# A change to a kernel

A Trainium2 kernel in Tile for eight cores. Each change is traced through the code before it is run; then its result is given, and at the end why.

## The inputs

From the reference program:

~~~python
kernel_name = 'mk_seq_postln_d1_jaxref_r8_66d5f3'
~~~

The reference program's inputs, by name, type and shape, before any split over the cores:

~~~text
L0_attn_x: bfloat16 [2, 2048, 128]
L0_attn_ln_gamma: bfloat16 [128]
L0_attn_ln_beta: bfloat16 [128]
L0_attn_in_proj_w: bfloat16 [512, 128]
L0_attn_conv_w: bfloat16 [256, 1, 4]
L0_attn_conv_b: bfloat16 [256]
L0_attn_x_proj_w: bfloat16 [96, 256]
L0_attn_dt_proj_w: bfloat16 [256, 64]
L0_attn_dt_proj_b: bfloat16 [256]
L0_attn_A_log: bfloat16 [256, 16]
L0_attn_D: bfloat16 [256]
L0_attn_out_proj_w: bfloat16 [128, 256]
L0_ffn_Wg: bfloat16 [128, 8]
L0_ffn_bg: bfloat16 [8]
L0_ffn_W1: bfloat16 [8, 128, 512]
L0_ffn_b1: bfloat16 [8, 512]
L0_ffn_W2: bfloat16 [8, 512, 128]
L0_ffn_b2: bfloat16 [8, 128]
~~~

## The kernel

This version passes the check below.

~~~python
import numpy as np
import ml_dtypes
import concourse.bass as bass
import concourse.tile as tile
from concourse import mybir
F32 = mybir.dt.float32
BF = mybir.dt.bfloat16
HF = mybir.dt.float16
ACTF = mybir.ActivationFunctionType
ALU = mybir.AluOpType
ALL8 = [list(range(8))]
def input_shard_spec():
    return {"L0_attn_x": ("core_a", None, None)}
def _tables():
    un = np.zeros((128, 4, 2, 128))
    red = np.zeros((128, 4, 2, 128))
    for b in range(2):
        for c in range(4):
            for h in range(2):
                for a in range(16):
                    for nh in range(2):
                        src = b * 64 + c * 16 + a
                        dst = nh * 64 + b * 32 + h * 16 + a
                        un[src, c, h, dst] = 1
                        red[dst, c, h, src] = 1
    first = np.zeros((128, 512))
    first[:, 0:128] = np.eye(128)
    first[:, 128:256] = 2 * np.eye(128)
    first[:, 256:320] = np.vstack([np.eye(64), np.eye(64)])
    first[:, 384:512] = np.eye(128, k=-1)
    first[0, 384:511] -= 1
    bf = ml_dtypes.bfloat16
    return first.astype(bf), un.reshape(128, 1024).astype(bf), red.reshape(128, 1024).astype(bf)
def kernel(tc, ins, outs):
    nc = tc.nc
    I = {k.replace("L0_attn_", "").replace("L0_ffn_", "f_"): v for k, v in ins.items()}
    I = {k: v[tuple(slice(None) for _ in v.shape)] for k, v in I.items()}
    out = outs[0][:, :, :]
    first_np, un_np, red_np = _tables()
    t_first = nc.inline_tensor(first_np, name="t_first")
    t_un = nc.inline_tensor(un_np, name="t_un")
    t_red = nc.inline_tensor(red_np, name="t_red")
    t_mask = nc.inline_tensor(np.array([[0.0], [1.0], [1.0], [1.0]], np.float32), name="t_mask")
    pid = nc.sync.partition_id()
    c = pid % 4
    from contextlib import ExitStack
    with ExitStack() as st:
        W = st.enter_context(tc.tile_pool(name="w", bufs=1))
        S = st.enter_context(tc.tile_pool(name="s", bufs=1))
        R = st.enter_context(tc.tile_pool(name="r", bufs=2))
        D = st.enter_context(tc.tile_pool(name="dr", bufs=1, space=bass.MemoryType.DRAM))
        PA = st.enter_context(tc.tile_pool(name="pa", bufs=2, space=bass.MemoryType.PSUM))
        PB = st.enter_context(tc.tile_pool(name="pb", bufs=2, space=bass.MemoryType.PSUM))
        PC = st.enter_context(tc.tile_pool(name="pc", bufs=1, space=bass.MemoryType.PSUM))
        PD = st.enter_context(tc.tile_pool(name="pd", bufs=2, space=bass.MemoryType.PSUM))
        PE_ = st.enter_context(tc.tile_pool(name="pe", bufs=1, space=bass.MemoryType.PSUM))
        xt = S.tile([128, 4, 128], BF, name="xt")
        xh = S.tile([12, 128], BF, name="xh")
        tab = W.tile([128, 512], BF, name="tab")
        w1p = W.tile([128, 8, 512], HF, name="w1p")
        pre = W.tile([128, 2], F32, name="pre")
        eps6 = W.tile([128, 1], F32, name="eps6")
        identb, id2, redA, shift = tab[:, 0:128], tab[:, 128:256], tab[:, 256:384], tab[:, 384:512]
        win = W.tile([128, 2, 2, 128], BF, name="win")
        cw = W.tile([128, 2, 4], BF, name="cw")
        vec = W.tile([128, 8], BF, name="vec")
        xpw = W.tile([96, 256], BF, name="xpw")
        dtw = W.tile([128, 2, 64], BF, name="dtw")
        opw = W.tile([128, 256], BF, name="opw")
        alog = W.tile([128, 8], BF, name="alog")
        unw = W.tile([128, 8, 128], BF, name="unw")
        redw = W.tile([128, 8, 128], BF, name="redw")
        maskt = W.tile([128, 1], F32, name="maskt")
        w1 = W.tile([128, 8, 512], BF, name="w1")
        w2 = W.tile([128, 8, 4, 128], BF, name="w2")
        b2 = W.tile([128, 8, 128], BF, name="b2")
        wg = W.tile([128, 8], BF, name="wg")
        wgf = W.tile([128, 8], F32, name="wgf")
        warm = W.tile([128, 512], BF, name="warm")
        identh = W.tile([128, 128], HF, name="identh")
        identf = W.tile([128, 128], F32, name="identf")
        xperm = W.tile([96, 96], BF, name="xperm")
        vecf = W.tile([128, 8], F32, name="vecf")
        ones_b = W.tile([128, 128], BF, name="ones_b")
        nhalf = W.tile([128, 8], F32, name="nhalf")
        dg = W.tile([128, 8, 128], BF, name="dg")
        wz = W.tile([128, 2, 128], HF, name="wz")
        xpt = W.tile([128, 2, 96], BF, name="xpt")
        dtt = W.tile([64, 2, 128], BF, name="dtt")
        owt = W.tile([128, 2, 128], BF, name="owt")
        A = W.tile([128, 8], F32, name="A")
        st6 = S.tile([128, 5, 6], F32, name="st6")
        mv = S.tile([128, 5, 2], F32, name="mv")
        rstd = S.tile([128, 5], F32, name="rstd")
        hT = S.tile([128, 4, 131], HF, name="hT")
        uc = S.tile([128, 2, 4, 128], HF, name="uc")
        sz = S.tile([128, 2, 4, 128], BF, name="sz")
        xd = S.tile([96, 512], HF, name="xd")
        dd = S.tile([128, 4, 2, 2, 128], BF, name="dd")
        uD = S.tile([128, 2, 4, 128], BF, name="uD")
        NA = 3
        ab = [S.tile([128, 8, 514], F32, name=f"ab{i}") for i in range(NA)]
        dbb = [S.tile([128, 8, 514], BF, name=f"dbb{i}") for i in range(2)]
        hsb = [S.tile([128, 8, 514], BF, name=f"hsb{i}") for i in range(2)]
        bcb = [S.tile([128, 2, 8, 512], HF, name=f"bcb{i}") for i in range(2)]
        zt = ab[2][:, 0:2, 2:514]
        xn = bcb[1][:, 0, 0:2, :].rearrange("p j t -> p (j t)")[:, 0:640].rearrange("p (k t) -> p k t", k=5)
        wconv = bcb[1][:, 1, 0:2, :].rearrange("p h (k d) -> p h k d", k=4)
        rc = [S.tile([128, 2, 2, 128], BF, name=f"rc{k}") for k in range(4)]
        bcd = [D.tile([32, 8, 128], HF, name=f"bcd{k}") for k in range(4)]
        yr = [S.tile([128, 256], BF, name=f"yr{k}") for k in range(4)]
        ev = [D.tile([8, 128, 128], BF, name=f"ev{k}") for k in range(4)]
        x1e = S.tile([128, 4, 129], F32, name="x1e")
        x1 = x1e[:, :, 0:128]
        x1T = S.tile([128, 4, 128], HF, name="x1T")
        acc = S.tile([128, 4, 128], F32, name="acc")
        wgt = S.tile([128, 4, 8], F32, name="wgt")
        fo = S.tile([128, 4, 128], BF, name="fo")
        shared = [t[:] for t in rc + bcd + yr + ev]
        EN = mybir.EngineType
        with tc.collective(replica_groups=ALL8, shared_outs=shared, sems=16) as cc, tc.manual_schedule(
            engines={EN.Pool, EN.DVE, EN.Activation, EN.PE, EN.SP}
        ):
            sm = cc.sems
            x = I["x"]
            ap = bass.AP
            nc.scalar.dma_start(out=cw[:], in_=I["conv_w"].rearrange("(h p) o k -> p h (o k)", p=128))
            nc.scalar.dma_start(out=tab[:], in_=t_first[:, :])
            nc.scalar.dma_start(out=win[:].rearrange("p q h m -> p (q h) m"), in_=I["in_proj_w"].rearrange("(g p) m -> p g m", p=128))
            v0 = x[0, bass.ds(c * 128, 128), :]
            nc.sync.dma_start(
                out=xt[:], in_=ap(v0.tensor, v0.offset, [[128, 128], [512 * 128, 4], [1, 128]], runtime_checks=v0.runtime_checks)
            )
            vh = x[0, bass.ds(c * 128 + 509, 3), :]
            nc.sync.dma_start(
                out=xh[3:12, :], in_=ap(vh.tensor, vh.offset, [[512 * 128, 3], [128, 3], [1, 128]], runtime_checks=vh.runtime_checks)
            )
            nc.sync.dma_start(out=xh[0:3, :], in_=x[0, bass.ds((c * 128 + 2045) % 2048, 3), :])
            nc.scalar.dma_start(out=xpw[:], in_=I["x_proj_w"][:, :])
            nc.scalar.dma_start(out=dtw[:], in_=I["dt_proj_w"].rearrange("(h p) m -> p h m", p=128))
            for i, nm in enumerate(["ln_gamma", "ln_beta"]):
                nc.gpsimd.dma_start(out=vec[:, i : i + 1], in_=I[nm].unsqueeze(1))
            for i, nm in enumerate(["conv_b", "dt_proj_b", "D"]):
                nc.gpsimd.dma_start(out=vec[:, 2 + 2 * i : 4 + 2 * i], in_=I[nm].rearrange("(h p) -> p h", p=128))
            nc.sync.dma_start(out=maskt[:], in_=t_mask[bass.ds(c, 1), :].to_broadcast([128, 1]))
            w2v = I["f_W2"].rearrange("e (q h) d -> h e q d", h=128)
            nc.sync.dma_start(out=unw[:].rearrange("p a b -> p (a b)"), in_=t_un[:, :])
            nc.sync.dma_start(out=w1[:], in_=I["f_W1"].rearrange("e d h -> d e h"))
            nc.sync.dma_start(out=w2[:, 0:4], in_=w2v[:, 0:4])
            for nh in range(2):
                for b in range(2):
                    va = I["A_log"][bass.ds(pid * 16, 16), nh * 8 : nh * 8 + 8]
                    nc.sync.dma_start(
                        out=alog[nh * 64 + b * 32 : nh * 64 + b * 32 + 32, :],
                        in_=ap(va.tensor, va.offset, [[128 * 16, 2], [16, 16], [1, 8]], runtime_checks=va.runtime_checks),
                    )
            nc.scalar.dma_start(out=opw[:], in_=I["out_proj_w"][:, :])
            nc.vector.memset(warm[:], 0.0)
            scr = [PD.tile([128, 512], F32, name="pd")[:]]
            def keep(n):
                for _ in range(n):
                    nc.tensor.matmul(scr[0], warm[:, 0:128], warm[:, 0 : scr[0].shape[-1]], start=scr[0].shape[-1] == 512, stop=scr[0].shape[-1] == 512, skip_group_check=True)
            keep(10)
            nc.gpsimd.memset(nhalf[:], -0.5)
            nc.gpsimd.memset(eps6[:], 1e-6)
            nc.scalar.activation(pre[:, 0:1], warm[:, 0:1], ACTF.Sqrt)
            nc.gpsimd.tensor_copy(vecf[:], vec[:])
            for t in ab:
                nc.gpsimd.memset(t[:, :, 0:2], 0.0)
            for t in dbb:
                nc.gpsimd.memset(t[:, :, 0:2], 0.0)
            nc.gpsimd.memset(ones_b[:], 1.0)
            nc.gpsimd.memset(x1e[:, :, 128:129], 1.0)
            nc.gpsimd.memset(b2[:], 0.0)
            nc.gpsimd.dma_start(out=w1p[127:128], in_=I["f_b1"].unsqueeze(0))
            nc.gpsimd.dma_start(out=wgf[127:128], in_=I["f_bg"].unsqueeze(0))
            nc.vector.tensor_copy(identh[:], identb)
            nc.vector.tensor_copy(identf[:], identb)
            nc.vector.tensor_copy(xperm[:, 0:64], identb[0:96, 0:64])
            nc.vector.tensor_copy(
                xperm[:, 64:96].rearrange("p (n q j) -> p n q j", n=2, q=2),
                identb[0:96, 64:96].rearrange("p (q n j) -> p n q j", n=2, q=2),
            )
            nc.vector.memset(mv[:, 4, :], 1.0)
            nc.vector.tensor_tensor(
                out=dg[:],
                in0=identb.unsqueeze(1).to_broadcast([128, 8, 128]),
                in1=cw[:].rearrange("p h k -> p (h k)").unsqueeze(2).to_broadcast([128, 8, 128]),
                op=ALU.mult,
            )
            for h in range(2):
                ps = PA.tile([128, 4, 128], F32, name="ps")
                nc.tensor.matmul(ps[:], win[:, 0, h, :], dg[:, 4 * h : 4 * h + 4, :], start=True, stop=True)
                if h == 0:
                    nc.scalar.copy(wconv[:, h], ps[:])
            pw_ = PC.tile([128, 4, 128], F32, name="py")
            for h in range(2):
                nc.tensor.matmul(pw_[:, h, :], win[:, 1, h, :], identb, start=True, stop=True)
            for k in range(4):
                nc.vector.bn_stats(st6[:, k, :], xt[:, k, :])
            nc.vector.bn_stats(st6[0:12, 4, :], xh[:])
            for k in range(4):
                nc.vector.bn_aggr(mv[:, k, :], st6[:, k, :])
            nc.vector.bn_aggr(mv[0:12, 4, :], st6[0:12, 4, :])
            nc.scalar.activation(rstd[:], mv[:, :, 1], ACTF.Sqrt, bias=eps6[:, 0:1])
            nc.scalar.copy(wconv[:, 1], ps[:])
            nc.vector.tensor_copy(wz[:], pw_[:, 0:2, :])
            nc.vector.reciprocal(rstd[:], rstd[:])
            pe1 = PE_.tile([128, 4, 128], F32, name="pe")
            for h in range(2):
                nc.tensor.matmul(pe1[:, h, 0:96], xpw[:, h * 128 : h * 128 + 128], xperm[0:96, 0:96], start=True, stop=True)
                nc.tensor.matmul(pe1[0:64, 2 + h, :], dtw[:, h, :], identb, start=True, stop=True)
            for h in range(2):
                nc.tensor.matmul(pw_[:, 2 + h, :], opw[:, h * 128 : h * 128 + 128], identb, start=True, stop=True)
            nc.scalar.copy(xpt[:], pe1[:, 0:2, 0:96])
            nc.scalar.copy(dtt[:], pe1[0:64, 2:4, :])
            nc.scalar.activation(pre[:, 1:2], warm[:, 0:1], ACTF.Silu)
            keep(4)
            for k in range(4):
                nc.vector.tensor_scalar(xn[:, k, :], xt[:, k, :], mv[:, k, 0:1], rstd[:, k : k + 1], ALU.subtract, ALU.mult)
            nc.vector.tensor_scalar(xn[0:12, 4, :], xh[:], mv[0:12, 4, 0:1], rstd[0:12, 4:5], ALU.subtract, ALU.mult)
            nc.vector.tensor_scalar_mul(owt[:], pw_[:, 2:4, :], 0.5)
            ps = PD.tile([128, 4, 128], F32, name="pd")
            for k in range(4):
                nc.tensor.matmul(ps[:, k, :], xn[:, k, :], identh[:], start=True, stop=True)
            ps2 = PE_.tile([128, 512], F32, name="pe")
            nc.tensor.matmul(ps2[:, 0:12], xn[0:12, 4, :], identh[0:12, 0:12], start=True, stop=True)
            keep(4)
            nc.vector.tensor_scalar(hT[:, 0:2, 3:131], ps[:, 0:2], vecf[:, 0:1], vecf[:, 1:2], ALU.mult, ALU.add)
            nc.scalar.activation(hT[:, 2:4, 3:131], ps[:, 2:4], ACTF.Identity, bias=vecf[:, 1:2], scale=vecf[:, 0:1])
            nc.vector.tensor_scalar(
                hT[:, :, 0:3], ps2[:, 0:12].rearrange("p (k t) -> p k t", k=4), vecf[:, 0:1], vecf[:, 1:2], ALU.mult, ALU.add
            )
            nc.vector.tensor_scalar_mul(hT[:, 0, 0:3], hT[:, 0, 0:3], maskt[:, 0:1])
            pz = [PC.tile([128, 512], F32, name="py"), PE_.tile([128, 512], F32, name="pe")]
            px = PD.tile([128, 512], F32, name="pd")
            n0 = n1 = 0
            def send_bc(k):
                return cc.remote_dma_broadcast_einops(
                    bcd[k][:], xd[64:96, k * 128 : k * 128 + 128], remote_sem=sm[k], repeat="R n t -> S n R t"
                )
            def send_rc(k):
                return cc.remote_dma_broadcast_einops(
                    rc[k][:].rearrange("p a b d -> p (a b d)"),
                    dd[:, k].rearrange("p a b d -> p (a b d)"),
                    remote_sem=sm[4 + k],
                    rearrange="R (S a) f -> S (R a) f",
                    sizes={"a": 16},
                )
            for h in range(2):
                nc.tensor.matmul(pz[h][:], wz[:, h, :], hT[:, :, 3:131], start=True, stop=True)
                nc.scalar.activation(zt[:, h], pz[h][:], ACTF.Tanh, scale=0.5)
                nc.vector.scalar_tensor_tensor(
                    sz[:, h].rearrange("p k t -> p (k t)"), zt[:, h], 1.0, pz[h][:], ALU.add, ALU.mult
                )
            pcv = [PA.tile([128, 4, 128], F32, name="ps") for _ in range(2)]
            for i in range(2):
                for h in range(2):
                    for kk in range(4):
                        nc.tensor.matmul(
                            pcv[i][:, 2 * h : 2 * h + 2],
                            wconv[:, h, kk, :],
                            hT[:, 2 * i : 2 * i + 2, kk : kk + 128],
                            start=(kk == 0),
                            stop=(kk == 3),
                        )
            for i in range(2):
                for h in range(2):
                    nc.scalar.activation(uc[:, h, 2 * i : 2 * i + 2], pcv[i][:, 2 * h : 2 * h + 2], ACTF.Silu, bias=vecf[:, 2 + h : 3 + h])
                for h in range(2):
                    nc.tensor.matmul(px[0:96, i * 256 : i * 256 + 256], xpt[:, h, :], uc[:, h, 2 * i : 2 * i + 2], start=(h == 0), stop=(h == 1))
                if i == 0:
                    nc.vector.tensor_copy(xd[64:96, 0:128], px[64:96, 0:128])
                    n0 = send_bc(0)
                nc.vector.tensor_copy(xd[0:64, i * 256 : i * 256 + 256], px[0:64, i * 256 : i * 256 + 256])
            nc.vector.tensor_copy(xd[64:96, 128:512], px[64:96, 128:512])
            for i in range(2):
                ps = PA.tile([128, 4, 128], F32, name="ps")
                for h in range(2):
                    nc.tensor.matmul(ps[:, 2 * h : 2 * h + 2], dtt[:, h, :], xd[0:64, i * 256 : i * 256 + 256], start=True, stop=True)
                for h in range(2):
                    nc.scalar.activation(dd[:, 2 * i : 2 * i + 2, 0, h, :], ps[:, 2 * h : 2 * h + 2], ACTF.Softplus, bias=vecf[:, 4 + h : 5 + h])
                nc.vector.tensor_tensor(
                    out=dd[:, 2 * i : 2 * i + 2, 1, :, :],
                    in0=dd[:, 2 * i : 2 * i + 2, 0, :, :],
                    in1=uc[:, :, 2 * i : 2 * i + 2, :].rearrange("p h k t -> p k h t"),
                    op=ALU.mult,
                )
                for k in (2 * i, 2 * i + 1):
                    n1 = send_rc(k)
                if i == 0:
                    for k in range(1, 4):
                        send_bc(k)
            for k in range(4):
                cc.wait_inc(sm[k], n0, acquire=[bcd[k][:]])
                cc.wait_inc(sm[4 + k], n1, acquire=[rc[k][:]])
            for h in range(2):
                nc.vector.tensor_scalar_mul(uD[:, h], uc[:, h], vecf[:, 6 + h : 7 + h])
            nc.vector.tensor_tensor(out=uD[:], in0=uD[:], in1=sz[:], op=ALU.mult)
            scr[0] = PD.tile([128, 512], F32, name="pd")[:]
            keep(7)
            nc.scalar.activation(A[:], alog[:], ACTF.Exp)
            nc.vector.tensor_scalar_mul(A[:], A[:], -1.0)
            def load_moe():
                nc.sync.dma_start(out=b2[0:1], in_=I["f_b2"].unsqueeze(0))
                nc.sync.dma_start(out=wg[:], in_=I["f_Wg"][:, :])
            def shift_w1(e):
                p = PA.tile([128, 512], F32, name="ps")
                nc.tensor.matmul(p[:], shift, w1[:, e, :], start=True, stop=True)
                nc.scalar.copy(w1p[0:127, e, :], p[0:127])
            def load_bc(k, q, lo=0, hi=8):
                bc = bcb[k % 2]
                for nh in range(2):
                    for b in range(2):
                        p0 = nh * 64 + b * 32
                        src = bcd[k][q * 8 + nh * 16 + lo : q * 8 + nh * 16 + hi, 4 * b : 4 * b + 4, :]
                        src = src.rearrange("n c t -> n (c t)").unsqueeze(0).to_broadcast([32, hi - lo, 512])
                        nc.sync.dma_start(out=bc[p0 : p0 + 32, q, lo:hi], in_=src)
            pdl = {}
            dut = {}
            pdu = {}
            def unperm_u(k):
                pdu[k] = PA.tile([128, 512], F32, name="ps")
                unperm_(k, 1, pdu[k])
                dut[k] = R.tile([128, 512], BF, name="du", bufs=4)
                nc.scalar.copy(dut[k][:], pdu[k][:])
            def unperm_d(k):
                pdl[k] = PB.tile([128, 512], F32, name="pb")
                unperm_(k, 0, pdl[k])
            def unperm_(k, q, pp):
                for c4 in range(4):
                    for h in range(2):
                        nc.tensor.matmul(
                            pp[:, c4 * 128 : c4 * 128 + 128], unw[:, c4 * 2 + h, :], rc[k][:, q, h, :], start=(h == 0), stop=(h == 1)
                        )
            def exp_(n):
                k, j = divmod(n, 8)
                nc.scalar.activation(ab[k % NA][:, j, 2:514], pdl[k][:], ACTF.Exp, scale=A[:, j : j + 1])
            def db(p, eng):
                k, q = divmod(p, 4)
                eng.tensor_tensor(
                    out=dbb[k % 2][:, 2 * q : 2 * q + 2, 2:514],
                    in0=dut[k][:].unsqueeze(1).to_broadcast([128, 2, 512]),
                    in1=bcb[k % 2][:, 0, 2 * q : 2 * q + 2],
                    op=ALU.mult,
                )
            def db1(j):
                nc.vector.tensor_tensor(out=dbb[0][:, j, 2:514], in0=dut[0][:], in1=bcb[0][:, 0, j], op=ALU.mult)
            def col(p):
                k, q = divmod(p, 4)
                if k:
                    f = nc.vector.tensor_copy if k == 1 else nc.scalar.copy
                    f(dbb[k % 2][:, 2 * q : 2 * q + 2, 1:2], hsb[(k - 1) % 2][:, 2 * q : 2 * q + 2, 513:514])
            def scan(n):
                k, j = divmod(n, 8)
                nc.vector.tensor_tensor_scan(hsb[k % 2][:, j], ab[k % NA][:, j], dbb[k % 2][:, j], 0.0, ALU.mult, ALU.add)
            def hc2(n):
                k, j = divmod(n, 8)
                nc.vector.tensor_tensor(
                    out=dbb[k % 2][:, j : j + 2, 2:514], in0=hsb[k % 2][:, j : j + 2, 2:514], in1=bcb[k % 2][:, 1, j : j + 2], op=ALU.mult
                )
            def hcs(ms):
                ms = list(ms)
                while ms:
                    if len(ms) > 1 and ms[1] == ms[0] + 1:
                        hc2(ms[0])
                        ms = ms[2:]
                    else:
                        hc(ms.pop(0), nc.vector)
            def hc(n, eng):
                k, j = divmod(n, 8)
                eng.tensor_tensor(out=dbb[k % 2][:, j, 2:514], in0=hsb[k % 2][:, j, 2:514], in1=bcb[k % 2][:, 1, j], op=ALU.mult)
            py = {}
            cnt = {}
            def red(n):
                k, j = divmod(n, 8)
                i = cnt.get(k, 0)
                cnt[k] = i + 1
                if n >= 29:
                    for h in range(2):
                        for c4 in range(4):
                            nc.tensor.matmul(
                                py[k][:, h * 128 : h * 128 + 128],
                                redw[:, c4 * 2 + h, :],
                                dbb[k % 2][:, j, 2 + c4 * 128 : 2 + c4 * 128 + 128],
                                start=False,
                                stop=(n == 31 and c4 == 3 and h == 1),
                                skip_group_check=True,
                            )
                    if n == 31:
                        ycopy(k, py[k])
                    return
                last = 7 if k < 3 else 4
                if i == 0:
                    py[k] = PC.tile([128, 512], F32, name="py")
                p = py[k]
                nc.tensor.matmul(p[:], redA, dbb[k % 2][:, j, 2:514], start=(i == 0), stop=(i == last))
                if i == last:
                    ya = R.tile([128, 512], BF, name="ya")
                    nc.scalar.copy(ya[:], p[:])
                    py[k] = ya
            def ycopy(k, p):
                ys = R.tile([128, 256], BF, name="ys")
                nc.scalar.copy(ys[:], p[:, 0:256])
                py[k] = ys
            def red2(k):
                p = PA.tile([128, 512], F32, name="ps") if k < 3 else PC.tile([128, 512], F32, name="py")
                for h in range(2):
                    for c4 in range(4):
                        nc.tensor.matmul(
                            p[:, h * 128 : h * 128 + 128],
                            redw[:, c4 * 2 + h, :],
                            py[k][:, c4 * 128 : c4 * 128 + 128],
                            start=(c4 == 0 and h == 0),
                            stop=(k < 3 and c4 == 3 and h == 1),
                            skip_group_check=True,
                        )
                if k == 3:
                    py[k] = p
                    return
                ycopy(k, p)
            def ysend(k):
                n = cc.remote_dma_broadcast_einops(yr[k][:], py[k][:], remote_sem=sm[8 + k], rearrange="R (S a) f -> S (R a) f", sizes={"a": 16})
                cc.wait_inc(sm[8 + k], n, acquire=[yr[k][:]])
            s3 = {}
            ygs = {}
            def s3a(k):
                yg = R.tile([128, 2, 128], BF, name="yg")
                nc.vector.tensor_tensor(out=yg[:], in0=yr[k][:].rearrange("p (h t) -> p h t", h=2), in1=sz[:, :, k, :], op=ALU.mult)
                ygs[k] = yg
            def s3a_pre(k):
                po = PE_.tile([128, 512], F32, name="pe")
                po = po[:, 0:128]
                nc.tensor.matmul(po, id2, xt[:, k, :], start=True, stop=False)
                for h in range(2):
                    nc.tensor.matmul(po, uD[:, h, k, :], owt[:, h, :], start=False, stop=False)
                s3[k] = po
            def s3a_pe(k):
                po, yg = s3[k], ygs[k]
                for h in range(2):
                    nc.tensor.matmul(po, yg[:, h, :], owt[:, h, :], start=False, stop=(h == 1))
                s3[k] = po
            def ln_stats(src):
                s6 = R.tile([128, 6], F32, name="s6")
                m2 = R.tile([128, 2], F32, name="m2")
                nc.vector.bn_stats(s6[:], src)
                nc.vector.bn_aggr(m2[:], s6[:])
                rs = R.tile([128, 1], F32, name="rs")
                nc.vector.tensor_scalar_add(rs[:], m2[:, 1:2], 1e-5)
                nc.gpsimd.tensor_tensor(out=rs[:], in0=rs[:], in1=nhalf[:, 0:1], op=ALU.pow)
                return m2, rs
            def s3b(k):
                s3[k] = (s3[k],) + ln_stats(s3[k])
            def s3c(k):
                po, m2, rs = s3[k]
                nc.vector.tensor_scalar(x1[:, k, :], po, m2[:, 0:1], rs[:, 0:1], ALU.subtract, ALU.mult)
            def s3c_pe(k):
                pt = PE_.tile([128, 512], F32, name="pe")[:, 0:128]
                nc.tensor.transpose(pt, x1e[:, k, 1:129], identf[:])
                x1Tf = R.tile([128, 128], F32, name="x1Tf")
                nc.scalar.copy(x1T[:, k, :], pt)
                nc.scalar.copy(x1Tf[:], pt)
                s3[k] = x1Tf
            def s3c_lg(k):
                x1Tf = s3[k]
                pg = PE_.tile([128, 512], F32, name="pe")
                nc.tensor.matmul(pg[:, 0:8], x1Tf[:], wgf[:], start=True, stop=True)
                s3[k] = pg
            def s3d(k):
                pg = s3[k]
                m8 = R.tile([128, 8], F32, name="m8")
                nc.vector.max(m8[:], pg[:, 0:8])
                nm = R.tile([128, 1], F32, name="nm")
                nc.vector.tensor_scalar_mul(nm[:], m8[:, 0:1], -0.5)
                s3[k] = (pg, m8, nm)
            def s3d_a(k):
                pg, m8, nm = s3[k]
                th = R.tile([128, 8], F32, name="th")
                nc.scalar.activation(th[:], pg[:, 0:8], ACTF.Tanh, bias=nm[:, 0:1], scale=0.5)
                lg = R.tile([128, 8], F32, name="lg")
                nc.scalar.copy(lg[:], pg[:, 0:8])
                pg = lg
                s3[k] = (pg, m8, th)
            def s3e(k):
                pg, m8, th = s3[k]
                dn = R.tile([128, 8], F32, name="dn")
                V = nc.vector
                ops = [
                    lambda: V.tensor_scalar(dn[:], th[:], -1.0, 1.0, ALU.mult, ALU.add),
                    lambda: V.reciprocal(dn[:], dn[:]),
                    lambda: V.scalar_tensor_tensor(ex[:], th[:], 1.0, dn[:], ALU.add, ALU.mult, accum_out=su[:]),
                    lambda: V.reciprocal(su[:], su[:]),
                    lambda: V.scalar_tensor_tensor(ex[:], pg[:, 0:8], m8[:, 1:2], ex[:], ALU.is_ge, ALU.mult),
                    lambda: V.tensor_scalar_mul(wgt[:, k, :], ex[:], su[:, 0:1]),
                ]
                ex = R.tile([128, 8], F32, name="ex")
                su = R.tile([128, 1], F32, name="su")
                drips.extend(ops)
            drips = []
            def drip():
                if drips:
                    drips.pop(0)()
            gts = {}
            pos = {}
            def moe1(k, e):
                moe1_pe(k, e)
                gelu(k, e)
            phs = {}
            def moe1_pe(k, e):
                ph = PA.tile([128, 4, 128], F32, name="ps")
                for q in range(4):
                    nc.tensor.matmul(ph[:, q, :], w1p[:, e, q * 128 : q * 128 + 128], x1T[:, k, :], start=True, stop=True)
                phs[k, e] = ph
            def gelu(k, e):
                ph = phs.pop((k, e))
                g = R.tile([128, 4, 128], BF, name="g", bufs=6)
                nc.scalar.activation(g[:], ph[:], ACTF.Gelu)
                gts[k, e] = g
            banks = []
            accp = []
            scaled = {}
            used = [0]
            owner = {}
            def moe2(k, e):
                if not banks:
                    banks.extend([PD.tile([128, 512], F32, name="pd"), PD.tile([128, 512], F32, name="pd"), PB.tile([128, 512], F32, name="pb")])
                i = used[0] % len(banks)
                if owner.get(i) in pos:
                    moe_dve(*owner[i])
                owner[i] = (k, e)
                po = banks[i][:, 0:128]
                used[0] += 1
                nc.tensor.matmul(po, ones_b[:], b2[:, e, :], start=True, stop=False)
                for q in range(4):
                    nc.tensor.matmul(po, gts[k, e][:, q, :], w2[:, e, q, :], start=False, stop=(q == 3))
                pos[k, e] = po
            def moe_pe(k, e):
                if e < 8:
                    moe1(k, e)
                if e >= 1:
                    moe2(k, e - 1)
            def moe_dve(k, e):
                if (k, e) not in pos:
                    return
                if on_act(k, e):
                    sc = R.tile([128, 128], HF, name="sc", bufs=4)
                    nc.scalar.activation(sc[:], pos.pop((k, e)), ACTF.Identity, scale=wgt[:, k, e : e + 1])
                    scaled[k, e] = sc
                    return
                src = x1[:, k, :] if e == 0 or (k, e) == (1, 4) else acc[:, k, :]
                nc.vector.scalar_tensor_tensor(
                    acc[:, k, :], pos.pop((k, e)), wgt[:, k, e : e + 1], src, ALU.mult, ALU.add
                )
            def on_act(k, e):
                return k == 0 or (k == 1 and e < 4)
            def moe_acc(k, e):
                o = accp[0][:, k * 128 : k * 128 + 128]
                nc.tensor.matmul(o, identh[:], scaled[k, e][:], start=(e == 0), stop=(k == 1 and e == 3), skip_group_check=True)
                if k == 0 and e == 7:
                    nc.tensor.matmul(o, identf[:], x1[:, k, :], start=False, stop=True, skip_group_check=True)
            def facc(k):
                return accp[0][:, k * 128 : k * 128 + 128] if k < 1 else acc[:, k, :]
            def fin_a(k):
                V = nc.vector
                s6 = R.tile([128, 6], F32, name="s6")
                m2 = R.tile([128, 2], F32, name="m2")
                rs = R.tile([128, 1], F32, name="rs")
                def last():
                    V.tensor_scalar_add(rs[:], m2[:, 1:2], 1e-5)
                    nc.gpsimd.tensor_tensor(out=rs[:], in0=rs[:], in1=nhalf[:, 0:1], op=ALU.pow)
                ops = [lambda: V.bn_stats(s6[:], facc(k)), lambda: V.bn_aggr(m2[:], s6[:]), last]
                if k == 1:
                    ops.insert(0, lambda: V.tensor_tensor(out=acc[:, 1, :], in0=acc[:, 1, :], in1=accp[0][:, 128:256], op=ALU.add))
                fins.extend(ops)
                s3[k] = (m2, rs)
            fins = []
            ov = out.rearrange("b (k c p) d -> k b c (p d)", k=4, c=4, p=128)
            def fin_b(k):
                m2, rs = s3[k]
                nc.vector.tensor_scalar(fo[:, k, :], facc(k), m2[:, 0:1], rs[:, 0:1], ALU.subtract, ALU.mult)
            def fin_c(k):
                n = cc.remote_dma_broadcast_einops(ev[k][:], fo[:, k, :], remote_sem=sm[12 + k], repeat="R p f -> S R p f")
                cc.wait_inc(sm[12 + k], n, acquire=[ev[k][:]])
                nc.sync.dma_start(out=ov[k], in_=ev[k][:].rearrange("(b c) p f -> b c (p f)", b=2))
            load_bc(0, 0, 0, 2)
            load_bc(0, 0, 2, 4)
            load_bc(0, 0, 4, 8)
            load_bc(0, 1, 0, 4)
            load_bc(0, 1, 4, 8)
            load_bc(1, 0)
            nc.sync.dma_start(out=redw[:].rearrange("p a b -> p (a b)"), in_=t_red[:, :])
            load_bc(1, 1)
            unperm_u(0)
            unperm_d(0)
            db1(0)
            for n in range(8):
                exp_(n)
                if n == 3:
                    unperm_u(1)
                    unperm_d(1)
            for n in range(8, 16):
                exp_(n)
                if n == 9:
                    unperm_u(2)
                    unperm_d(2)
            for n in range(16, 24):
                exp_(n)
                if n == 17:
                    unperm_u(3)
            load_moe()
            for p in range(1, 4):
                db(p, nc.gpsimd)
            slots = {}
            pslots = {}
            mslots = {}
            def put(n, f, *a):
                slots.setdefault(n, []).append((f, a))
            def putp(n, f, *a):
                pslots.setdefault(n, []).append((f, a))
            for k in range(3):
                putp((12, 20, 27)[k], s3a_pre, k)
            for k, tt in ((0, (13, 14, 15, 17, 18, 18, 19, 19, 20)), (1, (20, 21, 22, 23, 24, 24, 25, 25, 26)), (2, (28, 29, 30, 99, 99, 99, 99, 99, 99))):
                for f, p_, n in zip((s3a, s3a_pe, s3b, s3c, s3c_pe, s3c_lg, s3d, s3d_a, s3e), (0, 1, 0, 0, 1, 1, 0, 1, 0), tt):
                    (putp if p_ else put)(n, f, k)
            seq = [(k, e) for k in range(4) for e in range(8)]
            mcount = {19: 1, 20: 1, 21: 1, 22: 2, 23: 1, 24: 2, 25: 1, 26: 2, 27: 2, 28: 1}
            aslots = {}
            cslots = {}
            i = 0
            for n in sorted(mcount):
                for _ in range(mcount[n]):
                    mslots.setdefault(n, []).append(i)
                    if i >= 2 and on_act(*seq[i - 2]):
                        at = max(n + 1, 23 + 5 * seq[i - 2][0])
                        aslots.setdefault(at, []).append(seq[i - 2])
                        cslots.setdefault(at + 1, []).append(seq[i - 2])
                    i += 1
            def moe_pos(i):
                if i < 32:
                    moe1(*seq[i])
                if i >= 2:
                    moe2(*seq[i - 2])
            on_pool = {1, 8, 16, 20, 24, 25, 26, 27, 28, 30}
            pool_q = []
            dve_q = []
            red_q = []
            for n in range(32):
                k, j = divmod(n, 8)
                for m in [m for m in pool_q if m <= n - 1]:
                    hc(m, nc.gpsimd)
                    pool_q.remove(m)
                if n % 2 == 0 and 4 <= n // 2 + 3 < 16:
                    db(n // 2 + 3, nc.gpsimd)
                if n == 10:
                    unperm_d(3)
                if n % 2 and 4 <= (n + 1) // 2 < 8:
                    col((n + 1) // 2)
                scan(n)
                if n % 2 and 8 <= (n + 5) // 2 < 16:
                    col((n + 5) // 2)
                if n == 0:
                    db1(1)
                    load_bc(2, 0)
                for fs in ((s3d, s3d_a), (s3e,)):
                    for f, a_ in slots.get(n, []) + pslots.get(n, []):
                        if f in fs:
                            f(*a_)
                drip()
                if n == 30:
                    hc(30, nc.gpsimd)
                else:
                    (pool_q if n in on_pool else dve_q).append(n)
                red_q.append(n)
                if j == 7:
                    hcs(dve_q)
                    dve_q = []
                for m in [m for m in red_q if m not in dve_q and m <= n - 3 - (m in on_pool) * (3 if n < 24 else 1) or (n == 30 and m < 29) or (n == 31 and m < 30)]:
                    if m == 29:
                        red2(3)
                    red(m)
                    red_q.remove(m)
                if 10 <= n < 18:
                    exp_(n + 14)
                    shift_w1(n - 10)
                if n == 16:
                    pw = PA.tile([128, 512], F32, name="ps")
                    nc.tensor.matmul(pw[:, 0:8], shift, wg[:], start=True, stop=True)
                    nc.scalar.copy(wgf[0:127], pw[0:127, 0:8])
                if n < 15:
                    keep(2)
                elif n == 15:
                    accp.append(PB.tile([128, 512], F32, name="pb"))
                    nc.tensor.matmul(accp[0][:], warm[:, 0:128], warm[:], start=True, stop=True, skip_group_check=True)
                    scr[0] = accp[0][:, 256:512]
                for f, a_ in pslots.get(n, ()):
                    if f in (s3a_pre, s3a_pe, s3c_pe):
                        f(*a_)
                for k_, e in cslots.get(n, ()):
                    moe_acc(k_, e)
                for k_, e in aslots.get(n, ()):
                    moe_dve(k_, e)
                lgs = [a_ for f, a_ in pslots.get(n, ()) if f is s3c_lg]
                for i in mslots.get(n, ()):
                    moe_pos(i)
                    if lgs:
                        s3c_lg(*lgs.pop())
                for a_ in lgs:
                    s3c_lg(*a_)
                if j == 0 and k >= 1:
                    for m in [m for m in red_q if m < n]:
                        red(m)
                        red_q.remove(m)
                if j == 1 and k >= 1:
                    red2(k - 1)
                for f, a_ in pslots.get(n, ()):
                    if f not in (s3d_a, s3a_pre, s3a_pe, s3c_pe, s3c_lg):
                        f(*a_)
                for f, a_ in slots.get(n, ()):
                    if f not in (s3d, s3e):
                        f(*a_)
                if 15 <= n < 26:
                    keep(2)
                drip()
                lag = 2 if n < 6 else 1
                ms = [m for m in dve_q if m <= n - lag]
                if ms and (len(ms) > 1 or ms[0] + 1 in on_pool or ms[0] <= n - 3 or n >= 29):
                    hcs(ms)
                    dve_q = [m for m in dve_q if m not in ms]
                drip()
                if j == 2 and k >= 1:
                    ysend(k - 1)
                if n == 10:
                    load_bc(2, 1)
                    load_bc(3, 0)
                if n in (13, 15):
                    e = n - 9
                    nc.sync.dma_start(out=w2[:, e : e + 2], in_=w2v[:, e : e + 2])
                if j == 7 and k == 1:
                    load_bc(3, 1)
            s3c(2)
            for m in red_q:
                red(m)
            ysend(3)
            s3c_pe(2)
            fin_a(0)
            while fins:
                fins.pop(0)()
            banks.append(PC.tile([128, 512], F32, name="py"))
            for q in (32, 33):
                for k, e in cslots.get(q, ()):
                    moe_acc(k, e)
                for k, e in aslots.get(q, ()):
                    moe_dve(k, e)
            def m1(i):
                if i < 32:
                    moe1(*seq[i])
            def m2_(i):
                moe2(*seq[i - 2])
            def ms(i):
                if not on_act(*seq[i - 2]):
                    moe_dve(*seq[i - 2])
            def pos_(i):
                m1(i)
                m2_(i)
                ms(i)
            def mix(a_):
                n = min(len(fins), len(drips))
                while drips or fins:
                    if drips:
                        drips.pop(0)()
                    if fins:
                        fins.pop(0)()
            def m1p(i):
                moe1_pe(*seq[i])
            def m1g(i):
                gelu(*seq[i])
            def dr(a_):
                q = drips or fins
                if q:
                    q.pop(0)()
            tail = [
                (m1, 14), (m2_, 14), (s3c_lg, 2), (ms, 14), (m1, 15), (s3d, 2), (m2_, 15), (s3d_a, 2), (ms, 15),
                (m1, 16), (s3a, 3), (s3e, 2), (dr, 0), (m2_, 16), (s3a_pre, 3), (dr, 0), (dr, 0),
                (m1, 17), (s3a_pe, 3), (ms, 16), (dr, 0), (dr, 0), (s3b, 3), (dr, 0), (m2_, 17), (ms, 17),
                (m1, 18), (m2_, 18), (s3c, 3), (ms, 18), (fin_b, 0), (fin_c, 0), (fin_a, 1), (dr, 0),
                (m1, 19), (m2_, 19), (ms, 19), (dr, 0),
                (m1, 20), (s3c_pe, 3), (m2_, 20), (ms, 20), (dr, 0),
                (m1p, 21), (s3c_lg, 3), (m1g, 21), (m2_, 21), (s3d, 3), (dr, 0), (ms, 21),
                (s3d_a, 3), (m1, 22), (m2_, 22), (s3e, 3), (dr, 0), (ms, 22), (dr, 0), (fin_b, 1), (fin_c, 1), (dr, 0),
                (m1, 23), (m2_, 23), (ms, 23), (dr, 0), (m1, 24), (m2_, 24), (dr, 0), (ms, 24), (dr, 0),
                (pos_, 25), (fin_a, 2), (dr, 0), (pos_, 26), (dr, 0),
                (pos_, 27), (dr, 0),
                (pos_, 28), (pos_, 29), (fin_b, 2), (fin_c, 2),
                (pos_, 30), (pos_, 31), (pos_, 32), (pos_, 33),
                (fin_a, 3), (mix, 0), (fin_b, 3), (fin_c, 3),
            ]
            for f, a_ in tail:
                f(a_)
~~~

## The check

Each version is built for the chip and then run in the instruction-level simulator with its race detector on. The run must end, and the outputs must be finite and agree with the reference within bounds. A version can fail by a data race, a semaphore race, a deadlock, NaN or inf, wrong values, a read of memory that it has not written, or a refusal by the build. The simulator fills memory that was never written with NaN and refuses most reads of bytes that still belong to an earlier tile. Tile gives a tile its slot at its first write; tiles of one tag take their slots in the order in which the code first writes them, while other ready work may be reordered; a deadlock over slots is found when the kernel is built.

## Change 1, to the kernel above

~~~diff
--- before.py
+++ after.py
@@ -73,7 +73,7 @@
         maskt = W.tile([128, 1], F32, name="maskt")
         w1 = W.tile([128, 8, 512], BF, name="w1")
         w2 = W.tile([128, 8, 4, 128], BF, name="w2")
-        b2 = W.tile([128, 8, 128], BF, name="b2")
+        b2 = W.tile([8, 128], BF, name="b2")
         wg = W.tile([128, 8], BF, name="wg")
         wgf = W.tile([128, 8], F32, name="wgf")
         warm = W.tile([128, 512], BF, name="warm")
@@ -81,7 +81,6 @@
         identf = W.tile([128, 128], F32, name="identf")
         xperm = W.tile([96, 96], BF, name="xperm")
         vecf = W.tile([128, 8], F32, name="vecf")
-        ones_b = W.tile([128, 128], BF, name="ones_b")
         nhalf = W.tile([128, 8], F32, name="nhalf")
         dg = W.tile([128, 8, 128], BF, name="dg")
         wz = W.tile([128, 2, 128], HF, name="wz")
@@ -115,6 +114,8 @@
         x1T = S.tile([128, 4, 128], HF, name="x1T")
         acc = S.tile([128, 4, 128], F32, name="acc")
         wgt = S.tile([128, 4, 8], F32, name="wgt")
+        wgh = S.tile([128, 4, 8], HF, name="wgh")
+        wTh = S.tile([8, 4, 128], HF, name="wTh")
         fo = S.tile([128, 4, 128], BF, name="fo")
         shared = [t[:] for t in rc + bcd + yr + ev]
         EN = mybir.EngineType
@@ -169,9 +170,7 @@
                 nc.gpsimd.memset(t[:, :, 0:2], 0.0)
             for t in dbb:
                 nc.gpsimd.memset(t[:, :, 0:2], 0.0)
-            nc.gpsimd.memset(ones_b[:], 1.0)
             nc.gpsimd.memset(x1e[:, :, 128:129], 1.0)
-            nc.gpsimd.memset(b2[:], 0.0)
             nc.gpsimd.dma_start(out=w1p[127:128], in_=I["f_b1"].unsqueeze(0))
             nc.gpsimd.dma_start(out=wgf[127:128], in_=I["f_bg"].unsqueeze(0))
             nc.vector.tensor_copy(identh[:], identb)
@@ -302,7 +301,7 @@
             nc.scalar.activation(A[:], alog[:], ACTF.Exp)
             nc.vector.tensor_scalar_mul(A[:], A[:], -1.0)
             def load_moe():
-                nc.sync.dma_start(out=b2[0:1], in_=I["f_b2"].unsqueeze(0))
+                nc.sync.dma_start(out=b2[:], in_=I["f_b2"][:, :])
                 nc.sync.dma_start(out=wg[:], in_=I["f_Wg"][:, :])
             def shift_w1(e):
                 p = PA.tile([128, 512], F32, name="ps")
@@ -492,6 +491,7 @@
                     lambda: V.reciprocal(su[:], su[:]),
                     lambda: V.scalar_tensor_tensor(ex[:], pg[:, 0:8], m8[:, 1:2], ex[:], ALU.is_ge, ALU.mult),
                     lambda: V.tensor_scalar_mul(wgt[:, k, :], ex[:], su[:, 0:1]),
+                    lambda: nc.gpsimd.tensor_copy(wgh[:, k, :], wgt[:, k, :]),
                 ]
                 ex = R.tile([128, 8], F32, name="ex")
                 su = R.tile([128, 1], F32, name="su")
@@ -530,9 +530,8 @@
                 owner[i] = (k, e)
                 po = banks[i][:, 0:128]
                 used[0] += 1
-                nc.tensor.matmul(po, ones_b[:], b2[:, e, :], start=True, stop=False)
                 for q in range(4):
-                    nc.tensor.matmul(po, gts[k, e][:, q, :], w2[:, e, q, :], start=False, stop=(q == 3))
+                    nc.tensor.matmul(po, gts[k, e][:, q, :], w2[:, e, q, :], start=(q == 0), stop=(q == 3))
                 pos[k, e] = po
             def moe_pe(k, e):
                 if e < 8:
@@ -558,6 +557,20 @@
                 nc.tensor.matmul(o, identh[:], scaled[k, e][:], start=(e == 0), stop=(k == 1 and e == 3), skip_group_check=True)
                 if k == 0 and e == 7:
                     nc.tensor.matmul(o, identf[:], x1[:, k, :], start=False, stop=True, skip_group_check=True)
+            pb2 = {}
+            def bias_t(k):
+                pt = accp[0][0:8, 384:512]
+                nc.tensor.matmul(pt, wgh[:, k, :], identh[:], start=True, stop=True, skip_group_check=True)
+                (nc.scalar.copy if k < 2 else nc.vector.tensor_copy)(wTh[:, k, :], pt)
+                pb2[k] = accp[0][:, 256:384]
+            def bias_mm(k):
+                if k < 2:
+                    o = accp[0][:, k * 128 : k * 128 + 128]
+                    nc.tensor.matmul(o, wTh[:, k, :], b2[:], start=False, stop=False, skip_group_check=True)
+                else:
+                    nc.tensor.matmul(pb2[k], wTh[:, k, :], b2[:], start=True, stop=True, skip_group_check=True)
+            def bias_add(k):
+                nc.vector.tensor_tensor(out=acc[:, k, :], in0=acc[:, k, :], in1=pb2[k], op=ALU.add)
             def facc(k):
                 return accp[0][:, k * 128 : k * 128 + 128] if k < 1 else acc[:, k, :]
             def fin_a(k):
@@ -691,14 +704,18 @@
                 elif n == 15:
                     accp.append(PB.tile([128, 512], F32, name="pb"))
                     nc.tensor.matmul(accp[0][:], warm[:, 0:128], warm[:], start=True, stop=True, skip_group_check=True)
-                    scr[0] = accp[0][:, 256:512]
+                    scr[0] = accp[0][:, 256:384]
                 for f, a_ in pslots.get(n, ()):
                     if f in (s3a_pre, s3a_pe, s3c_pe):
                         f(*a_)
                 for k_, e in cslots.get(n, ()):
                     moe_acc(k_, e)
+                    if e == 0:
+                        bias_mm(k_)
                 for k_, e in aslots.get(n, ()):
                     moe_dve(k_, e)
+                if n in (22, 28):
+                    bias_t(n // 28)
                 lgs = [a_ for f, a_ in pslots.get(n, ()) if f is s3c_lg]
                 for i in mslots.get(n, ()):
                     moe_pos(i)
@@ -782,15 +799,15 @@
                 (m1, 14), (m2_, 14), (s3c_lg, 2), (ms, 14), (m1, 15), (s3d, 2), (m2_, 15), (s3d_a, 2), (ms, 15),
                 (m1, 16), (s3a, 3), (s3e, 2), (dr, 0), (m2_, 16), (s3a_pre, 3), (dr, 0), (dr, 0),
                 (m1, 17), (s3a_pe, 3), (ms, 16), (dr, 0), (dr, 0), (s3b, 3), (dr, 0), (m2_, 17), (ms, 17),
-                (m1, 18), (m2_, 18), (s3c, 3), (ms, 18), (fin_b, 0), (fin_c, 0), (fin_a, 1), (dr, 0),
+                (m1, 18), (dr, 0), (bias_t, 2), (m2_, 18), (bias_mm, 2), (s3c, 3), (ms, 18), (fin_b, 0), (fin_c, 0), (fin_a, 1), (dr, 0),
                 (m1, 19), (m2_, 19), (ms, 19), (dr, 0),
                 (m1, 20), (s3c_pe, 3), (m2_, 20), (ms, 20), (dr, 0),
                 (m1p, 21), (s3c_lg, 3), (m1g, 21), (m2_, 21), (s3d, 3), (dr, 0), (ms, 21),
                 (s3d_a, 3), (m1, 22), (m2_, 22), (s3e, 3), (dr, 0), (ms, 22), (dr, 0), (fin_b, 1), (fin_c, 1), (dr, 0),
-                (m1, 23), (m2_, 23), (ms, 23), (dr, 0), (m1, 24), (m2_, 24), (dr, 0), (ms, 24), (dr, 0),
-                (pos_, 25), (fin_a, 2), (dr, 0), (pos_, 26), (dr, 0),
+                (m1, 23), (m2_, 23), (ms, 23), (dr, 0), (m1, 24), (m2_, 24), (dr, 0), (ms, 24), (dr, 0), (dr, 0),
+                (pos_, 25),(bias_add, 2), (fin_a, 2), (dr, 0), (pos_, 26), (dr, 0),
                 (pos_, 27), (dr, 0),
-                (pos_, 28), (pos_, 29), (fin_b, 2), (fin_c, 2),
+                (pos_, 28), (bias_t, 3), (pos_, 29), (bias_mm, 3), (bias_add, 3), (fin_b, 2), (fin_c, 2),
                 (pos_, 30), (pos_, 31), (pos_, 32), (pos_, 33),
                 (fin_a, 3), (mix, 0), (fin_b, 3), (fin_c, 3),
             ]
~~~

### Trace

1. The hunks, in order.
 - `b2` shrinks from `[128, 8, 128]` to `[8, 128]`.
 - `ones_b` and its memset go, and so does the memset of `b2`.
 - `wgh` `[128,4,8]` and `wTh` `[8,4,128]`, both fp16, are new.
 - `load_moe` now loads all of `f_b2` into `b2[:]`.
 - `s3e` gets a seventh drip, a Pool copy of `wgt[:, k]` to `wgh[:, k]`.
 - `moe2` loses its bias matmul, and `start` moves to `q == 0`.
 - `bias_t`, `bias_mm` and `bias_add` are new. They use `accp[0]` columns 0:256, 256:384 and 384:512 (partitions 0:8).
 - `scr[0]` narrows to `accp[0][:, 256:384]`.
 - The main loop calls `bias_mm` after `moe_acc(k, 0)`, and `bias_t` at n = 22 and n = 28.
 - The tail gains two `dr`, plus bias calls for k = 2 and 3.

2. Algebra. The old code put `b2[e]` inside each expert's output, which was then scaled by `wgt[:, k, e]`. The sum over e is wgt[k] times `b2`. `bias_t` gives `wgh.T @ I`, an [8,128] transpose. `bias_mm` gives `wTh.T @ b2`, [128,128] with contraction over 8 experts on partitions 0 to 7 of both operands. The shapes and the sum agree.

3. Who writes `b2`? `nc.sync.dma_start(out=b2[:], in_=I["f_b2"][:, :])` fills all 8 rows, in `load_moe()` before the scan loop. The first reader is `bias_mm(0)` at n = 24. No other use of `b2` or `ones_b` remains: the one matmul that took them is deleted. With that matmul gone, does the bank keep stale sums? `start=(q == 0)` opens the group, so the first product overwrites.

4. Is `wgh[:, 0]` written before `bias_t(0)` reads it at n = 22? The slot list gives `s3e` n = 20 for k = 0, and it runs just before the first `drip()`. There are three drips per trip: n = 20 pops ops 1 to 3, n = 21 pops 4 to 6, and the first drip of n = 22 pops op 7. `if n in (22, 28)` stands later in that trip, so the copy precedes the read. The op is an fp32-to-fp16 copy between SBUF tiles, legal on Pool.

5. k = 1: `s3e` is at 26, so ops 1-3 at 26, 4-6 at 27, and op 7 in the first drip of 28. `bias_t(28 // 28)` is `bias_t(1)`, later in trip 28. The list was empty after 22, so nothing shifts the count.

6. k = 2 in the tail. After `(s3e, 2)` the `dr` entries are: one before `(m2_, 16)`, two after `(s3a_pre, 3)`, two after `(ms, 16)`, one after `(s3b, 3)`, and the new one after `(m1, 18)`. That is seven, so `(bias_t, 2)` follows the copy. `dr` prefers `drips`, and `fins` was emptied before the tail. `fin_a(1)` comes later with four ops, popped by the `dr` there, after 19, after 20 and after `(s3d, 3)`. They are gone before `(fin_b, 1)`.

7. k = 3. After `(s3e, 3)`: one `dr`, one after `(ms, 22)`, one after `(fin_c, 1)`, one after `(ms, 23)`, one after `(m2_, 24)`, and two after `(ms, 24)`, the second new. Seven again, before `(bias_t, 3)`. The three ops of `fin_a(2)` take the `dr` before 26, after 26 and after 27, which is before `(fin_b, 2)`.

8. The serious question: `bias_t` uses `start=True` in the bank where moe sums accumulate. The Trainium skill's PSUM page states that such a matmul clears the written-bits of the whole 2 KiB bank on the quadrants it writes. Here that is partitions 0-31, all 512 columns. If a group is open, its next matmul overwrites its partial sum with no error. The schedule must be run.
 `mcount` places i = 0 at 19, 1 at 20, 2 at 21, 3-4 at 22, 5 at 23, 6-7 at 24, 8 at 25, 9-10 at 26, 11-12 at 27, 13 at 28. With `at = max(n + 1, 23 + 5*k)` the `cslots` are: (0,0), (0,1), (0,2) at 24; (0,3) at 25; (0,4), (0,5) at 26; (0,6) at 27; (0,7) at 28; (1,0), (1,1), (1,2) at 29; (1,3) at 30.

9. `bias_t(0)` at 22 precedes (0,0) at 24, whose own start clears the bits anyway. `bias_t(1)` at 28 comes after that trip's `cslots` loop, where (0,7) and the `identf` matmul with `stop=True` finish k = 0. The k = 1 group opens at 29. `bias_t(2)` and `bias_t(3)` come after (1,3) at 30. No start falls inside an open group. The same page says that only bits are cleared, not data, so columns 0:256 keep their sums for `fin_a(1)` and `fin_b(0)`.

10. `bias_mm(0)` and `bias_mm(1)` use `start=False`. They are issued right after `moe_acc(k, 0)`, which with start set the bits of those 128 columns on all partitions. They therefore add. For k = 1, `moe_acc(1, 0)` start clears bits of k = 0's columns, but nothing writes there afterwards.

11. `keep` with the narrower `scr[0]`: the width is 128, so start is False, and `warm[:, 0:128]` matches. It writes or adds zeros to 256:384 until n = 25. `pb2` is not written until the tail, by `bias_mm(2)` with start, so zeros cannot meet it. `pt` at 384:512 is outside the new `scr`.

12. `bias_add(2)`: `pos_(25)` ends with `moe_dve(2, 7)`, since seq[23] = (2,7). `acc[:, 2]` was first written at `(ms, 18)`. `bias_add` then precedes `fin_a(2)`, whose statistics read it. `bias_add(3)` comes after `pos_(29)`, i.e. (3,3); (3,4) to (3,7) take `acc` as source, so the bias stays in the sum. It has one PSUM input (`pb2`) and one SBUF input, which is legal on VectorE.

13. Reuse of 256:384 and 384:512: `bias_t(3)` overwrites `pt` after the DVE copy of k = 2, and `bias_mm(3)` overwrites `pb2` after `bias_add(2)`. In both cases the reader is earlier in the code. All are accesses to one PSUM tile, so Tile orders them; it also serializes two engines on one bank of one tensor. That covers ACT reading `pt` while `keep` writes the bank.

14. Slots and cycles: no new pooled tile is made, and `accp[0]` simply lives longer. After `banks` takes the other `pb` slot, no later `pb` tile is requested. Every new dependency points backward in code order, including PE on Pool on DVE at n = 22, so no cycle forms.

15. Types and space: fp16 by bf16 matmul already occurs with `xpt` and `uc`, so `wTh` with `b2` has a built precedent; the products go to fp32 PSUM. Rounding normalised weights to fp16 is small beside the bf16 data. `b2` and `ones_b` free about 2 KiB per partition and the new tiles take 1088 bytes, so space falls.

16. Weighing: no fault is found. The riskiest access is `bias_t`'s `start=True` in the shared `accp[0]` bank; it closes because `cslots` ends k = 0 at 28 before `if n in (22, 28)` and starts k = 1 at 29. The drip counts land exactly on the seventh op each time. The forecast is a pass.

Verdict before the run: it passes the check (chance of passing: 91 in 100).

### Result

The version passed the check.

## Why change 1 passed

A near version deadlocked:

~~~text
concourse.bass_interp.DeadlockException: Deadlock detected!
Tile pe_1006 (needed by I-1007, InstMatmult from kernel.py::563) is waiting for a slot of tag 'pe' (without tag= or offset=, a tile's tag is its name) of pool 'pe' (bufs=1); all of that tag's slots are held by pe_999.
If the tiles on a line above must be live at the same time, raise bufs= for their tag or give some of them another tag.
Core 0, ins I-1008, InstTensorCopy from kernel.py::564 deadlocked waiting for instruction I-1007, InstMatmult from kernel.py::563 to complete in instruction I-1008
[cut]
~~~

From that version to this one (the hunks that bear on the fault; 3 others are left out):

~~~diff
--- before.py
+++ after.py
@@ -560,8 +560,8 @@
             pb2 = {}
             def bias_t(k):
-                pt = PE_.tile([128, 512], F32, name="pe")
-                nc.tensor.matmul(pt[0:8, 0:128], wgh[:, k, :], identh[:], start=True, stop=True)
-                (nc.scalar.copy if k < 2 else nc.vector.tensor_copy)(wTh[:, k, :], pt[0:8, 0:128])
-                pb2[k] = pt
+                pt = accp[0][0:8, 384:512]
+                nc.tensor.matmul(pt, wgh[:, k, :], identh[:], start=True, stop=True, skip_group_check=True)
+                (nc.scalar.copy if k < 2 else nc.vector.tensor_copy)(wTh[:, k, :], pt)
+                pb2[k] = accp[0][:, 256:384]
             def bias_mm(k):
                 if k < 2:
@@ -715,6 +715,6 @@
                 for k_, e in aslots.get(n, ()):
                     moe_dve(k_, e)
-                if n in (22, 27):
-                    bias_t(n // 27)
+                if n in (22, 28):
+                    bias_t(n // 28)
                 lgs = [a_ for f, a_ in pslots.get(n, ()) if f is s3c_lg]
                 for i in mslots.get(n, ()):
~~~

The fragile place is where `bias_t` gets its PSUM. It now writes `accp[0][0:8, 384:512]`, inside a tile already held, so it needs no slot.

The near version asked for `PE_.tile([128, 512], F32, name="pe")`, and `pe` has `bufs=1`. At n = 27 it called `bias_t(1)` after `s3a_pre(2)` had taken the slot. That `po` gets its last matmuls from `s3a_pe(2)` at n = 29 and its last read from `s3c(2)` after the loop. PE would have to pass `bias_t` to reach `s3a_pe(2)`, while `bias_t` waits for that release: a cycle.

The message fits, likely as this pair. If tiles and instructions share one counter, pe_999 is followed by three `s3a_pre` matmuls, one `moe_acc(0, 6)`, the `sc` tile and its activation, then pe_1006, I-1007 and I-1008. The rule, a one-slot tag requested while its holder still has later work that queues behind the request on the same engine, comes from the message and the code.

Sharing the bank is safe because `bias_t`'s `start=True`, which per the Trainium skill's PSUM page clears the bank's bits on the quadrant it writes, never lands inside an open sum: (0,7) closes at n = 28 before `bias_t(1)`, and (1,0) opens at 29.

The trace in hindsight. The forecast was right. One clause is false as worded: step 14's "no new pooled tile is made", since `wgh` and `wTh` are new tiles of pool `S`, each under its own tag. What holds is that no new PSUM tile is made; that decides against the near version's deadlock, and steps 8 and 9 close the risk that the shared bank brought in: the recounted slots give (0,7) at 28, (1,0) at 29 and (1,3) at 30. The drip counts recount to seven ops for each k, and step 15's 1088 bytes to 64 + 1024. The simulator pass settles the doubts over slots and operand legality for the check; the chip was not run. No step rested on left-out lines.

To carry over. When a change adds a scratch PSUM tile to a tag with `bufs=1`, check that the current holder's last matmul and last read come before the new tile's first write. If a shared accumulation bank is used instead, check that no `start=True` falls inside an open sum on the same quadrant.
